# A change to a kernel

A Trainium2 kernel in raw Bass. Each change is traced through the code before it is run; then its result is given, and at the end why.

## The inputs

The reference program's inputs, by name, type and shape:

~~~text
x: float32 [16, 64, 512]
ctx_4096: float32 [16, 64, 512]
pos_BxS2: int32 [16, 64]
mask_BxSxS2_ik0: int32 [16, 64, 64]
L0_xattn_Wq: float32 [64, 64]
L0_xattn_bq: float32 [64]
L0_xattn_Wk: float32 [64, 64]
L0_xattn_bk: float32 [64]
L0_xattn_Wv: float32 [64, 64]
L0_xattn_bv: float32 [64]
L0_xattn_Wo: float32 [64, 64]
L0_xattn_bo: float32 [64]
L0_ffn_Wg: float32 [1376, 512]
L0_ffn_Wu: float32 [1376, 512]
L0_ffn_Wd: float32 [512, 1376]
L0_ffn_ag: float32 [1376]
L0_ffn_au: float32 [1376]
L0_ffn_ad: float32 [512]
L1_xattn_Wq: float32 [512, 4096]
L1_xattn_Wk: float32 [512, 1024]
L1_xattn_Wv: float32 [512, 1024]
L1_xattn_Wo: float32 [4096, 512]
L1_ffn_gate_w: float32 [512, 8]
L1_ffn_expert_w: float32 [8, 512, 512]
~~~

## The kernel

This version passes the check below. Parts that the changes do not touch are left out, as marked.

~~~python
from contextlib import ExitStack
import concourse.bass as bass
import numpy as np
from concourse import mybir
F32 = mybir.dt.float32
F32R = mybir.dt.float32r
I32 = mybir.dt.int32
U32 = mybir.dt.uint32
ALU = mybir.AluOpType
ACT = mybir.ActivationFunctionType
AX_X = mybir.AxisListType.X
P = 128
BATCH, SEQ, E = 16, 64, 512
TT = BATCH * SEQ // P
EC = E // P
EPS = 1e-5
WARM_UP = 7
WH, WD, WIN = 8, 8, 16
BLK = 16
KEYS = 2 * BLK
PAD = WIN // 2
UNIT_T = 128
UNITS_PER_TILE = E // UNIT_T
# ... lines 24 to 26 left out
GRP = HEADS // KVH
QC = GRP * HD
KVC = 2 * HD
MAX_POS, THETA = 512, 10000.0
MASKED = -1e9
EXPERTS = 8
# ... lines 33 to 40 stand in the diff
    c[:, C_ID:C_HM] = np.eye(P)
    c[:, C_HM:C_HH] = (p[:, None] % SEQ) // WD == np.arange(WH)
    c[:, C_HH:C_BAND] = (p[:, None] % (SEQ // 2)) // WD == np.arange(WH // 2)
    j, t = np.arange(KEYS), p % BLK
    inside = (j[None] >= t[:, None]) & (j[None] < t[:, None] + WIN)
    c[:, C_BAND:C_IOTA] = np.where(inside, 0.0, -1e30)
    e = np.arange(EXPERTS)
    c[:, C_IOTA:C_BASE] = e
# ... lines 49 to 55 stand in the diff
def rotary_table():
    inv = (1.0 / np.float32(THETA) ** (np.arange(0, HD, 2, dtype=np.float32) / np.float32(HD))).astype(np.float32)
    f = np.arange(MAX_POS, dtype=np.float32)[:, None] * inv[None]
    return np.concatenate([np.cos(f), np.cos(f), np.sin(f), -np.sin(f)], -1).astype(np.float32)
def live(n, total):
    return not isinstance(n, int) or 0 <= n < total
# ... lines 62 to 76 left out
def views(room, *sizes):
    ends = np.cumsum(sizes).tolist()
    return [room[:, end - size:end] for end, size in zip(ends, sizes)]
def allocator(nc, stack):
    def sb(name, shape, dt=F32):
        return stack.enter_context(nc.sbuf_tensor(name, shape, dt))
    def sem(name):
        return stack.enter_context(nc.semaphore(name))
    return sb, sem
def norm_stats(nc, vec, src, tiles, stats, mv, veps, sem_stats, sem_aggr, sem_veps, loaded=None):
# ... lines 87 to 95 left out
    nc.vector.tensor_scalar(veps[:, some], mv[:, some, 1], EPS, None, ALU.add).then_inc(sem_veps, 1)
class NormedRows:
# ... lines 98 to 101 left out
    def __init__(self, nc, sh, st, name, rows):
        sem = allocator(nc, st)[1]
        self.nc, self.sh = nc, sh
        self.stats, self.mv, self.veps, self.std, self.rstd, self.spare = sh.norm_buffers
        self.rows = rows
        (self.counted, self.aggregated, self.eps_added, self.rooted, self.inverted, self.normed, self.transposed,
         self.high_done, self.low_done) = (sem(name + x) for x in
# ... lines 109 to 122 left out
    def aggregate(self, vec, t, slot):
        one = slice(slot, slot + 1)
        self.nc.vector.bn_aggr(self.mv[:, slot, :], self.stats[:, slot, :]).then_inc(self.aggregated, 1)
        vec.wait_ge(self.aggregated, t + 1)
        self.nc.vector.tensor_scalar(self.veps[:, one], self.mv[:, one, 1], EPS, None, ALU.add).then_inc(self.eps_added, 1)
    def root(self, act, t, slot):
        one = slice(slot, slot + 1)
        act.wait_ge(self.eps_added, t + 1)
        self.nc.scalar.activation(self.std[:, one], self.veps[:, one], ACT.Sqrt).then_inc(self.rooted, 1)
    def normalise(self, vec, t, slot):
        one = slice(slot, slot + 1)
        vec.wait_ge(self.rooted, t + 1)
        self.nc.vector.reciprocal(self.rstd[:, one], self.std[:, one]).then_inc(self.inverted, 1)
        vec.wait_ge(self.inverted, t + 1)
        self.nc.vector.tensor_scalar(self.row(t, slot).unsqueeze(1), self.sh.X[:, bass.ds(t, 1), :], self.mv[:, one, 0],
                                     self.rstd[:, one], ALU.subtract, ALU.mult).then_inc(self.normed, 1)
# ... lines 139 to 146 left out
    def high(self, act, t, bank):
        act.wait_ge(self.transposed, t + 3)
        self.nc.scalar.activation(self.sh.NTh[:, :, t * P:(t + 1) * P], bank.rearrange("p (c n) -> p c n", c=EC),
                                  ACT.Copy).then_inc(self.high_done, 1)
# ... lines 151 to 184 left out
def window_attention(nc, sh, d, norm, ffn):
# ... lines 186 to 189 left out
    with ExitStack() as st:
        sb, sem = allocator(nc, st)
# ... lines 192 to 211 left out
        blank = sb("wa_blank", [P, E])
# ... lines 213 to 219 left out
        x_loaded, ctx_loaded = ([part for a, b in LOADS for part in [sem(f"wa_{x}{a}")] * (b - a)] for x in ("x", "ctx"))
# ... lines 221 to 223 left out
        S = {x: sem("wa_" + x) for x in names}
        with nc.Block() as block:
            @block.sync
            def _(sp):
                def load(dst, name, done, a, b):
                    sp.dma_start(dst[:, a:b, :], d[name][2 * a:2 * b, :, :].rearrange("(t b) s e -> (b s) t e", b=2)
                                 ).then_inc(done[a], 16)
                load(sh.X, "x", x_loaded, *LOADS[0])
                sp.dma_start(sh.const[:], d["consts"][:, :C_BASE]).then_inc(S["const_loaded"], 16)
# ... lines 233 to 235 left out
                load(sh.CTX, "ctx", ctx_loaded, *LOADS[0])
                load(sh.X, "x", x_loaded, *LOADS[1])
                load(sh.CTX, "ctx", ctx_loaded, *LOADS[1])
                sp.wait_ge(S["zeroed"], 2)
                sp.wait_ge(S["const_loaded"], 16)
# ... lines 241 to 248 stand in the diff
                for _ in range(WARM_UP):
                    nc.tensor.matmul(PJ, wT[:, 0, :], wT[:].rearrange("p a b -> p (a b)"), start=True, stop=True)
                pe.wait_ge(S["const_loaded"], 16)
                pe.wait_ge(S["loaded"], 128)
                for b2 in range(2):
# ... lines 254 to 259 left out
                def project_context(t, which, done):
                    ctx = sh.CTX[:, bass.ds(t, 1), :].rearrange("p a e -> p (a e)")
                    nc.tensor.matmul(PJ, wT[:, which, :], ctx, start=True, stop=True).then_inc(done, 1)
                def step(n, u, t):
                    q = u % 4
                    if live(t + 1, TT):
                        if q == 0:
                            if not isinstance(t, int) or t >= 0:
                                pe.wait_ge(S["v_ready"], t + 1)
                            if not isinstance(t, int) or t >= 2:
                                pe.wait_ge(norm.low_done, t - 1)
# ... lines 271 to 279 left out
                    if q == 3 and live(t - 2, TT - 1):
                        if live(t + 1, TT):
                            pe.wait_ge(S["v_ready"], t + 2)
                        else:
                            pe.wait_ge(norm.low_done, t - 1)
# ... lines 285 to 310 left out
                    if live(n, UNITS):
                        for g in range(2):
                            for i in range(4):
                                for b2 in range(2):
                                    rows = slice(b2 * SEQ, (b2 + 1) * SEQ)
# ... lines 316 to 338 left out
                    if live(m, UNITS):
                        for g in range(2):
                            for quarter in range(4):
                                for i in range(4):
                                    rows = slice(i * KEYS, (i + 1) * KEYS)
# ... lines 344 to 352 left out
            def _(vec):
                def statistics(k, tiles):
# ... lines 355 to 357 left out
                    nc.vector.reciprocal(rstd[:, some], std[:, some]).then_inc(S["rstd"], 1)
                    vec.wait_ge(S["rstd"], k)
                statistics(1, range(FIRST))
                vec.wait_ge(S["const_loaded"], 16)
# ... lines 362 to 367 left out
                def normalise(t, slot):
                    if not isinstance(t, int) or t >= 2:
                        vec.wait_ge(S["q_mm"], t - 1)
                    one = bass.ds(t, 1)
                    nc.vector.tensor_scalar(xn[:, slot:slot + 1, :], sh.X[:, one, :], mv[:, one, 0], rstd[:, one],
                                            ALU.subtract, ALU.mult).then_inc(S["normed"], 1)
                def add_bias(t, which, mm, dst, ready):
                    vec.wait_ge(S[mm], t + 1)
                    nc.vector.tensor_scalar(dst, PJ, bias[:, which:which + 1], None, ALU.add).then_inc(S[ready], 1)
# ... lines 377 to 379 left out
                def step(n, u, t):
# ... lines 381 to 387 left out
                    if live(m, UNITS):
                        vec.wait_ge(S["banded"], m + 1)
                        nc.vector.reduce_max(mx[:, w, :], sm[:, w, :, :], AX_X).then_inc(S["maxed"], 1)
# ... lines 391 to 403 left out
                    if q == 1 and live(t - 2, TT - 1):
                        norm.count(vec, t - 2, slot)
                        norm.await_count(vec, t - 2)
# ... lines 407 to 412 left out
                    if live(m, UNITS):
                        vec.wait_ge(S["exped"], m + 1)
                        nc.vector.reduce_sum(su[:, w, :], sm[:, w, :, :], AX_X).then_inc(S["summed"], 1)
                        vec.wait_ge(S["summed"], m + 1)
                        nc.vector.reciprocal(rc[:, w, :], su[:, w, :]).then_inc(S["recip"], 1)
# ... lines 418 to 433 left out
                    if live(m, UNITS):
# ... lines 435 to 437 left out
                        nc.vector.scalar_tensor_tensor(x, AO.rearrange("p (a e) -> p a e", a=1), bias[:, 3:4], x,
                                                       ALU.add, ALU.add).then_inc(S["x_added"], 1)
                    m = n - 4
                    if live(m, UNITS):
# ... lines 442 to 445 left out
                        for h in range(HH):
                            part = OH[:, :, h * 2 * BLK:(h + 1) * 2 * BLK]
                            if h == 0:
                                nc.vector.tensor_scalar(own, part, hh4[:, h:h + 1], None, ALU.mult).then_inc(S["selected"], 1)
                            else:
                                vec.wait_ge(S["selected"], (HH - 1) * m + h)
                                nc.vector.scalar_tensor_tensor(own, part, hh4[:, h:h + 1], own, ALU.mult,
                                                               ALU.add).then_inc(S["selected" if h < HH - 1 else "oh_copied"], 1)
# ... lines 454 to 460 left out
            def _(gp):
                nc.gpsimd.memset(wT[:], 0.0).then_inc(S["zeroed"], 1)
                nc.gpsimd.memset(blank[:], 0.0).then_inc(S["zeroed"], 1)
                nc.gpsimd.memset(ffn.agu, 0.0).then_inc(ffn.agu_zeroed, 1)
                for padded in (kp, vp):
                    nc.gpsimd.memset(padded[:, :, 0:PAD], 0.0).then_inc(S["padded"], 1)
                    nc.gpsimd.memset(padded[:, :, PAD + E:], 0.0).then_inc(S["padded"], 1)
                norm.give_credits(gp)
                gp.wait_ge(S["const_loaded"], 16)
                def step(n, u, t):
# ... lines 471 to 477 left out
                    if live(m, UNITS):
                        gp.wait_ge(S["recip"], m + 1)
                        s = sm[:, w, :, :]
                        nc.gpsimd.tensor_tensor(s, s, rc[:, w, :].unsqueeze(2).broadcast_to([P, 16, KEYS]),
                                                ALU.mult).then_inc(S["probs"], 1)
                    if live(n, UNITS):
                        gp.wait_ge(S["keyed"], n + 1)
                        s = sm[:, u % 4, :, :]
                        nc.gpsimd.tensor_tensor(s, s, band.unsqueeze(1).broadcast_to([P, 16, KEYS]),
                                                ALU.add).then_inc(S["banded"], 1)
                pipeline(gp, step, *STEPS)
            @block.scalar
            def _(act):
# ... lines 491 to 495 left out
                act.wait_ge(S["const_loaded"], 16)
                def step(n, u, t):
# ... lines 498 to 502 left out
                    if live(m, UNITS):
# ... lines 504 to 506 left out
                        nc.scalar.activation(vt[:, (u - 3) % 2, :, :].rearrange("p g x -> p (g x)"), VT,
                                             ACT.Copy).then_inc(S["vt_copied"], 1)
# ... lines 509 to 524 left out
                    if isinstance(n, int) and c < TT:
                        act.wait_ge(S["ct_tr"], c + 1)
                        nc.scalar.activation(sh.CTh[:, :, c * P:(c + 1) * P], CT[c % 2].rearrange("p (c n) -> p c n", c=EC),
                                             ACT.Copy).then_inc(S["ct_hi"], 1)
# ... lines 529 to 532 left out
class GatedInputs:
    SIZE = 7 * E + 2 * IT
    def __init__(self, nc, st, room, d):
        sem = allocator(nc, st)[1]
# ... lines 537 to 541 left out
        self.loaded = [sem("ff_loaded0"), sem("ff_loaded1")]
        self.agu_zeroed, self.scales = sem("ff_agu_zeroed"), sem("ff_scales")
    def load(self, sp, i, slot):
        w, done = width(i), self.loaded[slot]
        rows = bass.ds(i * P, w)
        sp.dma_start(self.graw[:w, slot, :], self.d["L0_Wg"][rows, :]).then_inc(done, 16)
# ... lines 548 to 561 left out
def gated_ffn(nc, sh, d, norm, ffn, next_norm, cross, spent):
    HALF = TT * P // 2
    STEPS = (0, 4, 10, IT + 2, 2, 2)
    with ExitStack() as st:
        sb, sem = allocator(nc, st)
# ... lines 567 to 577 left out
        T = [sh.PS[:, 0, :], sh.PS[:, 1, :]]
        G, U = sh.PS[:, 2, :], sh.PS[:, 3, :]
        D = sh.PS[:, 4:8, :]
        names = ("columns d_scaled g_tr u_tr d_tr g_hi u_hi d_hi g_split u_split d_split "
                 "g_mm u_mm silu gated h_hi h_split d_mm added").split()
        S = {x: sem("ff_" + x) for x in names}
# ... lines 584 to 807 left out
class CrossInputs:
    SPLITS = {10: (0, 1), 11: (2,), 12: (3,)}
    def __init__(self, nc, sh, st, d):
        sb, sem = allocator(nc, st)
        self.nc, self.sh, self.d = nc, sh, d
        self.raw = sb("ca_raw", [P, 2, QC])
# ... lines 814 to 884 left out
def cross_attention(nc, sh, d, norm, next_norm, cross):
# ... lines 886 to 889 left out
    with ExitStack() as st:
        sb, sem = allocator(nc, st)
        ident = sh.const[:, C_ID:C_HM]
        raw, kvraw, wq, cap, cosT, sinT = cross.raw, cross.kvraw, cross.wq, cross.cap, cross.cosT, cross.sinT
# ... lines 894 to 911 left out
        S = {x: sem("ca_" + x) for x in names}
# ... lines 913 to 923 left out
        with nc.Block() as block:
            @block.sync
            def _(sp):
# ... lines 927 to 938 left out
                for p in range(EC):
                    sp.wait_ge(S["w_split"], 8 * KVH - 1 + p)
                    sp.dma_start(raw[:, p % 2, :], d["experts"][0, p * P:(p + 1) * P, :]).then_inc(cross.raw_loaded[p % 2], 16)
# ... lines 942 to 952 left out
            def _(pe):
                def step(n, u, g):
                    past = not isinstance(n, int)
                    t, j = u % TT, u % 2
                    if live(n, UNITS):
# ... lines 958 to 969 left out
                        if not past and j == 0 and n < TT:
                            pe.wait_ge(norm.low_done, n + 3)
# ... lines 972 to 980 left out
                    rows, tiles, banks = rows_due(n)
# ... lines 982 to 1019 left out
                    if live(m, UNITS):
# ... lines 1021 to 1023 left out
                        for b2 in range(2):
                            rows = slice(b2 * SEQ, (b2 + 1) * SEQ)
# ... lines 1026 to 1030 left out
            def _(act):
# ... lines 1032 to 1038 left out
                def step(n, u, g):
                    past = not isinstance(n, int)
                    rows, tiles, banks = rows_due(n)
# ... lines 1042 to 1055 left out
                    if live(n, UNITS):
# ... lines 1057 to 1062 left out
                        nc.scalar.activation(V[:, u % 4, :], KV[:, HD:], ACT.Copy).then_inc(S["kv_copied"], 1)
                    m = n - 3
                    if live(m, UNITS):
# ... lines 1066 to 1068 left out
                        nc.scalar.activation(pT, PP, ACT.Copy).then_inc(S["pp_copied"], 1)
# ... lines 1070 to 1091 left out
            def _(vec):
                norm.await_credits(vec)
# ... lines 1094 to 1096 left out
                def step(n, u, g):
                    past = not isinstance(n, int)
                    t, j = u % TT, u % 2
                    rows, tiles, banks = rows_due(n)
                    if tiles:
                        if n == UNITS:
                            rows.await_credits(vec)
# ... lines 1104 to 1108 left out
                    if live(m, UNITS):
                        vec.wait_ge(S["exped"], m + 1)
                        nc.vector.reduce_sum(su[:, w, :], sm[:, w, :, :], AX_X).then_inc(S["summed"], 1)
                        vec.wait_ge(S["summed"], m + 1)
                        nc.vector.reciprocal(rc[:, w, :], su[:, w, :]).then_inc(S["recip"], 1)
# ... lines 1114 to 1122 left out
                    if live(m, UNITS):
                        vec.wait_ge(S["o_mm"], m + 1)
                        x = sh.X[:, (t - 5) % TT, :]
                        nc.vector.tensor_tensor(x, x, O, ALU.add).then_inc(S["added"], 1)
# ... lines 1127 to 1143 left out
                    if live(m, UNITS):
# ... lines 1145 to 1148 left out
                        nc.vector.scalar_tensor_tensor(
                            s.rearrange("p (h b) k -> p h (b k)", h=2), SC.rearrange("p (h k) -> p h k", h=2), HD ** -0.5,
                            cap[:, (t - 2) % TT, :].unsqueeze(1).broadcast_to([P, 2, P]),
                            ALU.mult, ALU.min).then_inc(S["capped"], 1)
                        vec.wait_ge(S["capped"], m + 1)
                        nc.vector.reduce_max(mx[:, w, :], s, AX_X).then_inc(S["maxed"], 1)
# ... lines 1155 to 1158 left out
            def _(gp):
# ... lines 1160 to 1175 left out
                def step(n, u, g):
# ... lines 1177 to 1179 left out
                    if live(m, UNITS):
                        gp.wait_ge(S["recip"], m + 1)
                        s = sm[:, w, :, :]
                        nc.gpsimd.tensor_tensor(s, s, rc[:, w, :].unsqueeze(2).broadcast_to([P, 4, SEQ]),
                                                ALU.mult).then_inc(S["probs"], 1)
                    if past or n != 0:
                        weights_low(n, u, g)
                    if live(n, UNITS):
# ... lines 1188 to 1191 left out
                        if not past and n == 2:
                            gp.wait_ge(norm.transposed, TT + 2)
                        parts = [x[:, 0:2 * PAIR].rearrange("p (m b q) -> p m b q", m=2, b=4) for x in (xc, xs)]
                        last = nc.gpsimd.tensor_tensor(qT[:, slot, j, :, :].rearrange("p b (m q) -> p m b q", m=2),
                                                       *parts, ALU.add)
                        if j == 1:
                            last = nc.gpsimd.tensor_tensor(kT[:, slot, :], xc[:, 2 * PAIR:], xs[:, 2 * PAIR:], ALU.add)
                        last.then_inc(S["roped"], 1)
                    m, w = n - 2, u % 2
                    if live(m, UNITS):
                        gp.wait_ge(S["maxed"], m + 1)
                        s = sm[:, w, :, :]
                        nc.gpsimd.tensor_tensor(s, s, mx[:, w, :].unsqueeze(2).broadcast_to([P, 4, SEQ]),
# ... lines 1205 to 1207 left out
                        weights_low(n, u, g)
                for p in range(EC):
                    gp.wait_ge(S["kv_hi"], p + 1)
                    low(split_source(p - EC, p - EC + 2 * TT, 0)[0]).then_inc(S["kv_split"], 1)
                first_wo_low(range(2))
                pipeline(gp, step, 0, *STEPS[1:])
# ... lines 1214 to 1226 stand in the diff
        xr, yr = (x.rearrange("p (a e) -> p a e", e=E) for x in views(sh.room, XR * E, YR * E))
        lg = sb("rf_lg", [P, TT, EXPERTS])
        top = sb("rf_top", [P, TT, EXPERTS])
        at = sb("rf_at", [P, TT, EXPERTS], U32)
        atf = sb("rf_atf", [P, TT, 2])
        pick = sb("rf_pick", [P, TT, 2, EXPERTS])
        both = sb("rf_both", [P, TT, EXPERTS])
        sofar = sb("rf_sofar", [P, EXPERTS])
        rank = sb("rf_rank", [P, TT, EXPERTS])
# ... lines 1236 to 1242 stand in the diff
        over = sb("rf_over", [P, EXPERTS, EXPERTS])
        tiles_of, ends = sb("rf_tiles_of", [P, EXPERTS]), sb("rf_ends", [P, EXPERTS])
        upsum = sb("rf_upsum", [P, EXPERTS, EXPERTS])
        passed = sb("rf_passed", [P, SLOT_TILES, EXPERTS - 1])
        before = sb("rf_before", [P, SLOT_TILES, EXPERTS - 1])
        expert, ahead, row = (sb("rf_" + x, [P, SLOT_TILES]) for x in ("expert", "ahead", "row"))
        in_ring = sb("rf_in_ring", [P, SLOT_TILES])
        plan_f = sb("rf_plan_f", [P, 3, SLOT_TILES])
        plan = sb("rf_plan", [P, 3, SLOT_TILES], I32)
        free_f = sb("rf_free_f", [P, EXPERTS])
        free_at = sb("rf_free_at", [P, EXPERTS], I32)
        T = [sh.PS[:, 0, :], sh.PS[:, 1, :]]
        LG, RK = ([sh.PS[:, first + step, 0:TT * EXPERTS].rearrange("p (t e) -> p t e", e=EXPERTS) for step in (0, 2)]
                  for first in (2, 3))
        TOTAL = sh.PS[:, 6, 0:EXPERTS]
# ... lines 1258 to 1264 stand in the diff
        S = {x: sem("rf_" + x) for x in names}
        with nc.Block() as block:
            @block.sync
            def _(sp):
                sp.dma_start(table[:], d["consts"][:, C_BASE:C_END]).then_inc(S["table_loaded"], 16)
                for k in range(EC, CHUNKS):
                    if k >= EC + RAW:
                        sp.wait_ge(S["w_split"], k - RAW + 1)
# ... lines 1273 to 1279 stand in the diff
            def place(e):
                return e % RING
            def raw_turn(k):
                return 16 * ((k - EC) // RAW + 1)
            @block.tensor
            def _(pe):
                def logits(tiles):
                    for t in tiles:
# ... lines 1288 to 1292 left out
                def ranks(tiles):
                    some = slice(tiles[0], tiles[-1] + 1)
                    pe.wait_ge(S["merged"], some.stop if tiles is EARLY else TT + 1)
                    nc.tensor.matmul(RK[tiles is LATE][:, some, :], tri, both[:, some, :], start=True, stop=False)
                    if tiles is LATE:
                        nc.tensor.matmul(RK[tiles is LATE][:, some, :], one, sofar[:].unsqueeze(1).broadcast_to([P, len(tiles), EXPERTS]),
# ... lines 1299 to 1308 left out
                pe.wait_ge(norm.low_done, TT + 1)
# ... lines 1310 to 1314 left out
                def turn(j):
                    pe.wait_ge(row_loaded[j % XR], 16 * (j // XR + 1))
# ... lines 1317 to 1321 left out
                pe.wait_ge(S["planned"], 1)
                turn(0)
                for j in range(SLOT_TILES):
# ... lines 1325 to 1329 left out
                    if j >= 4:
                        pe.wait_ge(S["y_copied"], j - 3)
                    pe.wait_ge(S["w_split"], need)
                    place_of = slice(j % TT * P, (j % TT + 1) * P)
                    for c in range(EC):
                        hi, lo = (W[:, bass.ds(at_ring, 1), part, c, :].rearrange("p a n -> p (a n)") for part in range(2))
                        last = mm3(nc, D[:, j % 4, :], sh.NTh[:, c, place_of], sh.NTl[:, c, place_of], hi, lo,
                                   c == 0, c == EC - 1)
                    last.then_inc(S["d_mm"], 1)
            @block.scalar
            def _(act):
                def expert_high(e):
                    for p in range(EC):
                        k = e * EC + p
                        act.wait_ge(raw_loaded[k % RAW], raw_turn(k))
                        nc.scalar.activation(W[:, place(e), 0, p, :], raw[:, k % RAW, :], ACT.Copy).then_inc(S["w_hi"], 1)
                def fetch(j):
                    act.wait_ge(S["planned"], 1)
                    if j >= XR:
                        act.wait_ge(S["x_tr"], j - XR + 1)
# ... lines 1350 to 1355 stand in the diff
                    norm.root(act, t, t % 2)
                for t in LATE:
                    norm.high(act, t, T[t % 2])
                for e in (1, 2, 3):
                    expert_high(e)
                act.wait_ge(S["weighed"], 1)
                nc.scalar.activation(e2[:], e2[:], ACT.Exp).then_inc(S["weighed"], 1)
                act.wait_ge(S["scattered"], 32 * TT)
                for j in range(XR):
                    fetch(j)
                for j in range(SLOT_TILES):
                    act.wait_ge(S["x_tr"], j + 1)
                    if j >= TT:
                        act.wait_ge(S["d_mm"], j - TT + 2)
                    nc.scalar.activation(sh.NTh[:, :, j % TT * P:(j % TT + 1) * P], T[j % 2].rearrange("p (c n) -> p c n", c=EC),
# ... lines 1371 to 1379 stand in the diff
                def expert_low(e):
                    for p in range(EC):
                        k = e * EC + p
                        gp.wait_ge(S["w_hi"], k - EC + 1)
                        nc.gpsimd.tensor_tensor(W[:, place(e), 1, p, :], raw[:, k % RAW, :], W[:, place(e), 0, p, :].bitcast(F32),
                                                ALU.subtract).then_inc(S["w_split"], 1)
                def scatter(tiles):
                    gp.wait_ge(S["slot_ready"], 1 if tiles is EARLY else 2)
                    for t in tiles:
                        for k in range(2):
                            gp.indirect_dma_start(d["slots"], bass.IndirectOffsetOnAxis(ap=slot[:, t, k:k + 1], axis=0),
                                                  norm.rows[t], None).then_inc(S["scattered"], 16)
                nc.gpsimd.memset(spare[:, 0:1], 0.0).then_inc(S["w_split"], EC)
                nc.gpsimd.memset(spare[:, 1:2], 0.0).then_inc(S["d_mm"], 1)
# ... lines 1394 to 1398 left out
                for e in range(RING, EXPERTS):
                    gp.wait_ge(S["planned"], 1)
                    done = gp.value_load(free_at[0:1, e - RING:e - RING + 1], min_val=1, max_val=SLOT_TILES + 1)
                    gp.wait_ge(S["d_mm"], done)
                    gp.sem_inc(S["planned"])
                    for p in range(EC):
                        k = e * EC + p
# ... lines 1406 to 1421 stand in the diff
                    some = slice(tiles[0], tiles[-1] + 1)
                    n = len(tiles)
                    vec.wait_ge(S["lg_mm"], some.stop)
                    nc.vector.tensor_copy(lg[:, some, :], LG[tiles is LATE][:, some, :]).then_inc(S["chain"], 1)
                    vec.wait_ge(S["chain"], counted + 1)
# ... lines 1427 to 1432 left out
                    nc.vector.tensor_copy(atf[:, some, :], at[:, some, 0:2]).then_inc(S["chain"], 1)
                    vec.wait_ge(S["chain"], counted + 2)
                    nc.vector.tensor_tensor(pick[:, some], iota.unsqueeze(1).unsqueeze(1).broadcast_to([P, n, 2, EXPERTS]),
                                            atf[:, some, :].unsqueeze(3).broadcast_to([P, n, 2, EXPERTS]),
                                            ALU.is_equal).then_inc(S["chain"], 1)
                    vec.wait_ge(S["chain"], counted + 3)
                    nc.vector.tensor_tensor(both[:, some, :], pick[:, some, 0, :], pick[:, some, 1, :], ALU.add
                                            ).then_inc(S["merged"], n)
                def give_slots(tiles, counted, turn):
# ... lines 1442 to 1444 left out
                    nc.vector.tensor_tensor(rank[:, some, :], RK[tiles is LATE][:, some, :], base.unsqueeze(1).broadcast_to([P, n, EXPERTS]),
                                            ALU.add).then_inc(S["chain"], 1)
# ... lines 1447 to 1451 left out
                    nc.vector.reduce_sum(slotf[:, some, :], placed[:, some], AX_X).then_inc(S["chain"], 1)
                    vec.wait_ge(S["chain"], counted + 3)
                    nc.vector.tensor_copy(slot[:, some, :], slotf[:, some, :]).then_inc(S["slot_ready"], 1)
# ... lines 1455 to 1458 left out
                nc.vector.reduce_sum(sofar[:], both[:, 0:TT - 2, :].rearrange("p t e -> p e t"), AX_X).then_inc(S["merged"], 1)
# ... lines 1460 to 1464 left out
                nc.vector.tensor_tensor(e2[:], top[:, :, 1], top[:, :, 0], ALU.subtract).then_inc(S["weighed"], 1)
# ... lines 1466 to 1470 left out
                nc.vector.tensor_tensor(over[:], tall(TOTAL, EXPERTS), wide(step_row, EXPERTS), ALU.is_gt).then_inc(S["chain"], 1)
                vec.wait_ge(S["chain"], 13)
                nc.vector.reduce_sum(tiles_of[:], over[:], AX_X).then_inc(S["chain"], 1)
                vec.wait_ge(S["chain"], 14)
                nc.vector.tensor_tensor(upsum[:], upto, wide(tiles_of[:], EXPERTS), ALU.mult).then_inc(S["chain"], 1)
                vec.wait_ge(S["chain"], 15)
                nc.vector.reduce_sum(ends[:], upsum[:], AX_X).then_inc(S["chain"], 1)
# ... lines 1478 to 1480 left out
                nc.vector.tensor_scalar(free_f[:], ends[:], 1.0, None, ALU.add).then_inc(S["chain"], 1)
                vec.wait_ge(S["chain"], 18)
                nc.vector.tensor_tensor(before[:], passed[:], wide(tiles_of[:, 0:EXPERTS - 1], SLOT_TILES), ALU.mult
                                        ).then_inc(S["chain"], 1)
                nc.vector.reduce_sum(expert[:], passed[:], AX_X).then_inc(S["chain"], 1)
                nc.vector.tensor_copy(free_at[:], free_f[:]).then_inc(S["chain"], 1)
                vec.wait_ge(S["chain"], 21)
                nc.vector.reduce_sum(ahead[:], before[:], AX_X).then_inc(S["chain"], 1)
                nc.vector.tensor_scalar(in_ring[:], expert[:], float(RING), -float(RING), ALU.is_ge, ALU.mult).then_inc(S["chain"], 1)
                nc.vector.tensor_scalar(plan_f[:, 1, :], expert[:], float(EC), float(EC), ALU.mult, ALU.add).then_inc(S["chain"], 1)
                vec.wait_ge(S["chain"], 24)
                nc.vector.tensor_tensor(plan_f[:, 0, :], expert[:], in_ring[:], ALU.add).then_inc(S["chain"], 1)
                nc.vector.tensor_tensor(row[:], tile_no, ahead[:], ALU.subtract).then_inc(S["chain"], 1)
                vec.wait_ge(S["chain"], 26)
                nc.vector.tensor_scalar(row[:], row[:], float(P), None, ALU.mult).then_inc(S["chain"], 1)
                vec.wait_ge(S["chain"], 27)
                nc.vector.scalar_tensor_tensor(plan_f[:, 2, :], expert[:], float(CAP), row[:], ALU.mult, ALU.add
                                               ).then_inc(S["chain"], 1)
                vec.wait_ge(S["chain"], 28)
                nc.vector.tensor_scalar(plan_f[:, 2, :], plan_f[:, 2, :], float(EXPERTS * CAP - P), None, ALU.min
                                        ).then_inc(S["chain"], 1)
# ... lines 1502 to 1549 stand in the diff
        sh = Shared()
        sh.X = st.enter_context(nc.sbuf_tensor("X", [P, TT, E], F32))
        sh.const = st.enter_context(nc.sbuf_tensor("const", [P, C_BASE], F32))
        sh.PS = st.enter_context(nc.psum_tensor("PS", [P, 8, 512], F32))
        sh.NTh, sh.NTl, sh.CTh, sh.CTl = (
            st.enter_context(nc.sbuf_tensor(x, [P, EC, TT * P], F32R)) for x in ("NTh", "NTl", "CTh", "CTl"))
        d["slots"], d["outs"] = (nc.dram_tensor(x, (rows, E), F32).ap()
                                 for x, rows in (("slots", EXPERTS * CAP), ("outs", SLOT_TILES * P)))
        sh.norm_buffers = NormedRows.buffers(allocator(nc, st)[0])
        sh.qT = st.enter_context(nc.sbuf_tensor("qT", [P, 4 * E], F32))
        norm1, norm2 = (NormedRows(nc, sh, st, name, views(sh.qT, E, E, E, E)[2:]) for name in ("n1", "n2"))
        sh.room = st.enter_context(nc.sbuf_tensor("room", [P, GatedInputs.SIZE], F32))
        ffn = GatedInputs(nc, st, sh.room, d)
        with nc.sbuf_tensor("CTX", [P, TT, E], F32) as sh.CTX:
            spent = window_attention(nc, sh, d, norm1, ffn)
        sh.W = st.enter_context(nc.sbuf_tensor("W", [P, RING, 2, EC, E], F32R))
        cross = CrossInputs(nc, sh, st, d)
        q_rows = views(sh.qT, E, E, E, E)
        norm3 = NormedRows(nc, sh, st, "n3", q_rows[:2] + views(cross.cosT, E, E) + views(cross.sinT, E, E) + q_rows[2:])
# ... lines 1569 to 1593 left out
~~~

## The check

Each version is built for the chip and then run in the instruction-level simulator with its race detector on. The run must end, and the outputs must be finite and agree with the reference within bounds. A version can fail by a data race, a semaphore race, a deadlock, NaN or inf, wrong values, a read of memory that it has not written, or a refusal by the build. The simulator fills memory that was never written with NaN and refuses most reads of bytes that still belong to an earlier tile.

## Change 1, to the kernel above

~~~diff
--- before.py
+++ after.py
@@ -33,8 +33,9 @@
 CAP = BATCH * SEQ
 SLOT_TILES = 2 * CAP // P + EXPERTS - 1
 RING = 4
-(C_ID, C_HM, C_HH, C_BAND, C_IOTA, C_BASE, C_STEP, C_LE, C_TILE, C_TRI, C_ONE, C_END) = np.cumsum(
-    [0, P, WH, WH // 2, KEYS, EXPERTS, EXPERTS, EXPERTS, EXPERTS * EXPERTS, SLOT_TILES, P, P]).tolist()
+YR = 3
+(C_ID, C_HM, C_HH, C_BAND, C_IOTA, C_BASE, C_STEP, C_LE, C_TILE, C_TURN, C_TRI, C_ONE, C_END) = np.cumsum(
+    [0, P, WH, WH // 2, KEYS, EXPERTS, EXPERTS, EXPERTS, EXPERTS * EXPERTS, SLOT_TILES, SLOT_TILES + 1, P, P]).tolist()
 def shape_constants():
     c = np.zeros((P, C_END), np.float32)
     p = np.arange(P)
@@ -49,7 +50,8 @@
     c[:, C_BASE:C_STEP] = CAP * e
     c[:, C_STEP:C_LE] = P * e
     c[:, C_LE:C_TILE] = (e[None] <= e[:, None]).reshape(-1)
-    c[:, C_TILE:C_TRI] = np.arange(SLOT_TILES)
+    c[:, C_TILE:C_TURN] = np.arange(SLOT_TILES)
+    c[:, C_TURN:C_TRI] = np.arange(SLOT_TILES + 1).reshape(-1, YR).T.reshape(-1)
     c[:, C_TRI:C_ONE] = p[:, None] < p[None]
     c[:, C_ONE:C_END] = 1.0
     return c
@@ -241,8 +243,10 @@
                 for e in range(EXPERTS):
                     sp.dma_start(d["slots"][e * CAP:(e + 1) * CAP, :].rearrange("(a p) e -> p a e", p=P),
                                  blank[:].unsqueeze(1).broadcast_to([P, CAP // P, E])).then_inc(S["const_loaded"], 16)
+                sp.dma_start(d["outs"].rearrange("(a p) e -> p a e", p=P),
+                             blank[:].unsqueeze(1).broadcast_to([P, SLOT_TILES, E])).then_inc(S["const_loaded"], 16)
                 ffn.first_loads(sp)
-                sp.wait_ge(S["const_loaded"], 16 + 16 * EXPERTS)
+                sp.wait_ge(S["const_loaded"], 32 + 16 * EXPERTS)
             @block.tensor
             def _(pe):
                 pe.wait_ge(S["zeroed"], 1)
@@ -1214,13 +1218,15 @@
 def routed_ffn(nc, sh, d, norm, cross):
     EARLY, LATE = range(TT - 2), range(TT - 2, TT)
     CHUNKS = EXPERTS * EC
-    XR, YR, RAW = 3, 3, 4
+    XR, RAW = 3, 4
+    HELD = TT + RAW
     with ExitStack() as st:
         sb, sem = allocator(nc, st)
         W, gw = sh.W, cross.gw
         iota = sh.const[:, C_IOTA:C_BASE]
         table = sb("rf_table", [P, C_END - C_BASE])
-        base, step_row, upto, tile_no, tri, one = views(table, EXPERTS, EXPERTS, EXPERTS * EXPERTS, SLOT_TILES, P, P)
+        base, step_row, upto, tile_no, turn_no, tri, one = views(
+            table, EXPERTS, EXPERTS, EXPERTS * EXPERTS, SLOT_TILES, SLOT_TILES + 1, P, P)
         upto = upto.rearrange("p (a b) -> p a b", a=EXPERTS)
         ident = sh.const[:, C_ID:C_HM]
         raw = sb("rf_raw", [P, RAW, E])
@@ -1236,7 +1242,14 @@
         placed = sb("rf_place", [P, TT, 2, EXPERTS])
         slotf = sb("rf_slotf", [P, TT, 2])
         slot = sb("rf_slot", [P, TT, 2], I32)
-        out_slot = sb("rf_out_slot", [P, TT, 2], I32)
+        ordered = sb("rf_ordered", [P, 2, TT])
+        out_slot = sb("rf_out_slot", [P, 2, TT], I32)
+        low_first = sb("rf_low_first", [P, 2, TT])
+        part_wt = sb("rf_part_wt", [P, 2, 2, TT])
+        use_wt = sb("rf_use_wt", [P, 2, TT])
+        sooner = sb("rf_sooner", [P, 2, SLOT_TILES + 1])
+        stores_f = sb("rf_stores_f", [P, 2 * YR])
+        stores = sb("rf_stores", [P, 2 * YR], I32)
         spare = sb("rf_spare", [P, 2])
         e2, s2 = sb("rf_e2", [P, TT]), sb("rf_s2", [P, TT])
         wt = sb("rf_wt", [P, 2, TT])
@@ -1258,7 +1271,8 @@
         D = sh.PS[:, 4:8, :]
         raw_loaded = [sem(f"rf_raw{x}") for x in range(RAW)]
         row_loaded = [sem(f"rf_row{x}") for x in range(XR)]
-        fetched = [sem(f"rf_fetched{x}") for x in range(RAW)]
+        fetched = [sem(f"rf_fetched{x}") for x in range(HELD)]
+        held = norm.rows + [raw[:, x, :] for x in range(RAW)]
         kept = [sem(f"rf_kept{x}") for x in range(YR)]
         names = ("lg_mm found merged rank_mm slot_ready scattered chain weighed planned w_hi w_split x_tr x_hi x_lo d_mm "
                  "y_copied stored combined table_loaded").split()
@@ -1273,7 +1287,7 @@
                     e, p = k // EC, k % EC
                     sp.dma_start(raw[:, k % RAW, :], d["experts"][e, p * P:(p + 1) * P, :]).then_inc(raw_loaded[k % RAW], 16)
                 for t in range(TT):
-                    sp.wait_ge(S["combined"], 2 * t + 2)
+                    sp.wait_ge(S["combined"], TT + t + 1)
                     sp.dma_start(d["out"][2 * t:2 * t + 2, :, :].rearrange("b s e -> (b s) e"),
                                  sh.X[:, t, :]).then_inc(S["stored"], 16)
                 sp.wait_ge(S["stored"], 16 * TT)
@@ -1350,6 +1364,10 @@
                     start = act.value_load(plan[0:1, 2, j:j + 1], min_val=0, max_val=EXPERTS * CAP - P)
                     act.dma_start(xr[:, j % XR, :], d["slots"][bass.ds(start, P), :]).then_inc(row_loaded[j % XR], 16)
                 def keep(j):
+                    act.wait_ge(S["d_mm"], j + 2)
+                    if j >= YR:
+                        act.wait_ge(kept[j % YR], 16 * (j // YR))
+                    nc.scalar.activation(yr[:, j % YR, :], D[:, j % 4, :], ACT.Copy).then_inc(S["y_copied"], 1)
                     act.wait_ge(S["y_copied"], j + 1)
                     act.dma_start(d["outs"][j * P:(j + 1) * P, :], yr[:, j % YR, :]).then_inc(kept[j % YR], 16)
                 for t in LATE:
@@ -1371,9 +1389,8 @@
                                          ACT.Copy).then_inc(S["x_hi"], 1)
                     if j + XR < SLOT_TILES:
                         fetch(j + XR)
-                    if j >= 2:
-                        keep(j - 2)
-                keep(SLOT_TILES - 2)
+                    if j >= 1:
+                        keep(j - 1)
                 keep(SLOT_TILES - 1)
             @block.gpsimd
             def _(gp):
@@ -1406,16 +1423,18 @@
                         gp.wait_ge(raw_loaded[k % RAW], raw_turn(k))
                         nc.gpsimd.tensor_copy(W[:, place(e), 0, p, :], raw[:, k % RAW, :]).then_inc(S["w_hi"], 1)
                     expert_low(e)
-                for j in range(SLOT_TILES - YR, SLOT_TILES):
-                    gp.wait_ge(kept[j % YR], 16 * (j // YR + 1))
                 gp.wait_ge(S["slot_ready"], 3)
-                for t in range(TT):
-                    for k in range(2):
-                        n = 2 * t + k
-                        if n >= RAW:
-                            gp.wait_ge(S["combined"], n - RAW + 1)
-                        gp.indirect_dma_start(raw[:, n % RAW, :], None, d["outs"],
-                                              bass.IndirectOffsetOnAxis(ap=out_slot[:, t, k:k + 1], axis=0)).then_inc(fetched[n % RAW], 16)
+                for k in range(2):
+                    for x in range(YR):
+                        done = gp.value_load(stores[0:1, YR * k + x:YR * k + x + 1], min_val=16, max_val=16 * (SLOT_TILES // YR + 1))
+                        gp.wait_ge(kept[x], done)
+                        gp.sem_inc(S["planned"])
+                    for t in range(TT):
+                        n = k * TT + t
+                        if n >= HELD:
+                            gp.wait_ge(S["combined"], n - HELD + 1)
+                        gp.indirect_dma_start(held[n % HELD], None, d["outs"],
+                                              bass.IndirectOffsetOnAxis(ap=out_slot[:, k, t:t + 1], axis=0)).then_inc(fetched[n % HELD], 16)
             @block.vector
             def _(vec):
                 def choose(tiles, counted, found):
@@ -1502,48 +1521,63 @@
                 vec.wait_ge(S["chain"], 29)
                 nc.vector.tensor_copy(plan[:], plan_f[:]).then_inc(S["planned"], 1)
                 def compact_slots():
+                    nc.vector.tensor_tensor(sooner[:], turn_no.unsqueeze(1).broadcast_to([P, 2, SLOT_TILES + 1]),
+                                            ends[:, EXPERTS - 2:].unsqueeze(2).broadcast_to([P, 2, SLOT_TILES + 1]), ALU.is_lt
+                                            ).then_inc(S["chain"], 1)
+                    vec.wait_ge(S["chain"], 30)
+                    nc.vector.reduce_sum(stores_f[:], sooner[:].rearrange("p a (x i) -> p (a x) i", x=YR), AX_X).then_inc(S["chain"], 1)
                     nc.vector.tensor_tensor(ends[:], ends[:], tiles_of[:], ALU.subtract).then_inc(S["chain"], 1)
-                    vec.wait_ge(S["chain"], 30)
+                    vec.wait_ge(S["chain"], 32)
+                    nc.vector.tensor_scalar(stores_f[:], stores_f[:], 16.0, None, ALU.mult).then_inc(S["chain"], 1)
                     nc.vector.scalar_tensor_tensor(ends[:], ends[:], float(P), base, ALU.mult, ALU.subtract).then_inc(S["chain"], 1)
-                    vec.wait_ge(S["chain"], 31)
+                    vec.wait_ge(S["chain"], 34)
+                    nc.vector.tensor_copy(stores[:], stores_f[:]).then_inc(S["chain"], 1)
                     nc.vector.tensor_tensor(rank[:], rank[:], wide(ends[:], TT), ALU.add).then_inc(S["chain"], 1)
-                    vec.wait_ge(S["chain"], 32)
+                    vec.wait_ge(S["chain"], 36)
                     nc.vector.tensor_tensor(placed[:], pick[:], rank[:].unsqueeze(2).broadcast_to([P, TT, 2, EXPERTS]), ALU.mult
                                             ).then_inc(S["chain"], 1)
-                    vec.wait_ge(S["chain"], 33)
+                    vec.wait_ge(S["chain"], 37)
                     nc.vector.reduce_sum(slotf[:], placed[:], AX_X).then_inc(S["chain"], 1)
-                    vec.wait_ge(S["chain"], 34)
-                    nc.vector.tensor_copy(out_slot[:], slotf[:]).then_inc(S["slot_ready"], 1)
-                def copy_out(j):
-                    vec.wait_ge(S["d_mm"], j + 2)
-                    if j >= YR:
-                        vec.wait_ge(kept[j % YR], 16 * (j // YR))
-                    nc.vector.tensor_copy(yr[:, j % YR, :], D[:, j % 4, :]).then_inc(S["y_copied"], 1)
+                    vec.wait_ge(S["chain"], 38)
+                    nc.vector.tensor_tensor(ordered[:, 0, :], slotf[:, :, 0], slotf[:, :, 1], ALU.min).then_inc(S["chain"], 1)
+                    nc.vector.tensor_tensor(ordered[:, 1, :], slotf[:, :, 0], slotf[:, :, 1], ALU.max).then_inc(S["chain"], 1)
+                    nc.vector.tensor_tensor(low_first[:, 0, :], slotf[:, :, 0], slotf[:, :, 1], ALU.is_lt).then_inc(S["chain"], 1)
+                    nc.vector.tensor_tensor(low_first[:, 1, :], slotf[:, :, 0], slotf[:, :, 1], ALU.is_gt).then_inc(S["chain"], 1)
+                    vec.wait_ge(S["chain"], 42)
+                    nc.vector.tensor_copy(out_slot[:], ordered[:]).then_inc(S["slot_ready"], 1)
+                def weigh():
+                    vec.wait_ge(S["weighed"], 2)
+                    nc.vector.tensor_scalar(s2[:], e2[:], 1.0, None, ALU.add).then_inc(S["chain"], 1)
+                    vec.wait_ge(S["chain"], 43)
+                    nc.vector.reciprocal(wt[:, 0, :], s2[:]).then_inc(S["chain"], 1)
+                    vec.wait_ge(S["chain"], 44)
+                    nc.vector.tensor_tensor(wt[:, 1, :], e2[:], wt[:, 0, :], ALU.mult).then_inc(S["chain"], 1)
+                    vec.wait_ge(S["chain"], 45)
+                    nc.vector.tensor_tensor(part_wt[:, 0], low_first[:], wt[:, 0:1, :].broadcast_to([P, 2, TT]), ALU.mult
+                                            ).then_inc(S["chain"], 1)
+                    for k in range(2):
+                        nc.vector.tensor_tensor(part_wt[:, 1, k, :], low_first[:, 1 - k, :], wt[:, 1, :], ALU.mult
+                                                ).then_inc(S["chain"], 1)
+                    vec.wait_ge(S["chain"], 48)
+                    nc.vector.tensor_tensor(use_wt[:], part_wt[:, 0], part_wt[:, 1], ALU.add).then_inc(S["chain"], 1)
                 for j in range(SLOT_TILES):
                     vec.wait_ge(S["x_hi"], j + 1)
                     tok = slice(j % TT * P, (j % TT + 1) * P)
                     nc.vector.tensor_tensor(sh.NTl[:, :, tok], T[j % 2].rearrange("p (c n) -> p c n", c=EC),
                                             sh.NTh[:, :, tok].bitcast(F32), ALU.subtract).then_inc(S["x_lo"], 1)
-                    if j:
-                        copy_out(j - 1)
                     if j == 3:
                         compact_slots()
-                copy_out(SLOT_TILES - 1)
-                vec.wait_ge(S["weighed"], 2)
-                nc.vector.tensor_scalar(s2[:], e2[:], 1.0, None, ALU.add).then_inc(S["chain"], 1)
-                vec.wait_ge(S["chain"], 35)
-                nc.vector.reciprocal(wt[:, 0, :], s2[:]).then_inc(S["chain"], 1)
-                vec.wait_ge(S["chain"], 36)
-                nc.vector.tensor_tensor(wt[:, 1, :], e2[:], wt[:, 0, :], ALU.mult).then_inc(S["chain"], 1)
-                vec.wait_ge(S["chain"], 37)
-                for t in range(TT):
-                    x = sh.X[:, t, :]
-                    for k in range(2):
-                        n = 2 * t + k
-                        vec.wait_ge(fetched[n % RAW], 16 * (n // RAW + 1))
+                    if j == 4:
+                        weigh()
+                vec.wait_ge(S["chain"], 49)
+                for k in range(2):
+                    for t in range(TT):
+                        n = k * TT + t
+                        x = sh.X[:, t, :]
+                        vec.wait_ge(fetched[n % HELD], 16 * (n // HELD + 1))
                         if k:
-                            vec.wait_ge(S["combined"], n)
-                        nc.vector.scalar_tensor_tensor(x, raw[:, n % RAW, :], wt[:, k, t:t + 1], x, ALU.mult, ALU.add
+                            vec.wait_ge(S["combined"], t + 1)
+                        nc.vector.scalar_tensor_tensor(x, held[n % HELD], use_wt[:, k, t:t + 1], x, ALU.mult, ALU.add
                                                        ).then_inc(S["combined"], 1)
 def two_layers_kernel(nc, d):
     with ExitStack() as st:
~~~

### Trace

1. Hunks in order.
- Constants: `YR = 3` global; new column block `C_TURN` of `SLOT_TILES + 1` columns.
- `shape_constants`: fills `C_TURN:C_TRI` with a transposed arange.
- Window attention, sync: new DMA `blank` → `d["outs"]` on `const_loaded`; final wait becomes `32 + 16 * EXPERTS`.
- `routed_ffn`: `HELD = TT + RAW`; `turn_no` view of `table`.
- New tiles `ordered`, `low_first`, `part_wt`, `use_wt`, `sooner`, `stores_f`, `stores`; `out_slot` becomes `[P, 2, TT]`.
- `fetched` grows to 12 semaphores; `held = norm.rows + raw`.
- Output store waits `combined >= TT + t + 1`.
- `keep(j)` on ScalarE takes over the copy `D` → `yr`; it is called as `keep(j - 1)`.
- GpSimd: static `kept` waits replaced by loaded counts; gathers ordered k then t, into `held`.
- VectorE: `copy_out` removed; `compact_slots` extended; `weigh` moved to j == 4; combine loop reordered.

2. Numbers. TT = 8, EC = 4, CAP = 1024, SLOT_TILES = 16 + 7 = 23, HELD = 12. `arange(24).reshape(-1, 3).T` is [0,3,..,21 | 1,4,..,22 | 2,5,..,23], so `(x i)` with x = 3, i = 8 holds the tiles of ring slot x. The `views` sizes follow the new cumsum order. SBUF grows by well under 2 KiB per partition; the total cannot be formed from the printed lines.

3. Blank DMA. It follows `sp.wait_ge(S["zeroed"], 2)`, so `blank` is written. It follows `sp.wait_ge(S["const_loaded"], 16)`, so value 16 is still met by the constants alone. Total 16 + 128 + 16 = 160 = 32 + 128, matching the final wait. All 2944 rows of `outs` are written before `routed_ffn`.

4. `chain` counts. `plan` copy follows wait 29. `sooner` 30; reduce 31 and `ends` subtract 32, wait 32; 33, 34, wait 34; 35, 36, wait 36; 37; 38; four ops 42. `weigh`: 43, 44, 45, then 46 to 48, `use_wt` 49, waited before the combine. Every wait equals the full count issued so far. Does the `ends` subtract overtake `sooner`'s read of `ends`? `wait_ge(S["chain"], 30)` closes it. `stores` (35) is complete at wait 36, before `slot_ready` reaches 3, which GpSimd awaits before its `value_load`.

5. Store counts. `ends` is the inclusive tile sum. `sooner[a]` counts tiles below `ends[6]` (k = 0) or `ends[7]` (k = 1) in ring slot x. A token's lower slot belongs to its lower expert, at most expert 6, so it lies below `ends[6] * P`; the upper lies below `ends[7] * P`. Expert 7 takes at most 1024 rows, so `ends[6] >= 8` and each count is at least 2, above `min_val=16`. `kept[x]` reaches 128, 128, 112; with `ends[7] <= 23`, slot 2 counts at most tiles 2..20, 7 of them, so 112 is reachable. No wait hangs here.

6. `keep` on ScalarE. `d_mm` starts at 1, so `d_mm >= j + 2` means tile j's matmuls finished. Trip j = 1: x_hi(1), fetch(4), keep(0). PE tile 0 needs x_lo(0), which depends on x_hi(0), issued earlier. PE at j = 4 waits `y_copied >= 1`, given by keep(0). Last: keep(21) at j = 22, then keep(22) waits `d_mm >= 24`. `yr` reuse: `kept[j % 3] >= 16 * (j // 3)`; one DMA per slot is in flight. Bank `D[j % 4]` is rewritten only after `y_copied >= j - 3`. Both orders hold.

7. Gather destinations. n = 0..7 write `norm.rows[0..7]`. Scatter reads of them ended: ScalarE waits `scattered >= 256` before fetch(0), and keeps follow that. n = 8..11 write `raw[0..3]`, whose last readers are GpSimd's `tensor_copy` and subtract for expert 7. Does anything order that DMA after them? `need` is 4·expert + 4; a tile of expert 7 waits `w_split >= 32`, and the k = 1 waits cover the keep of tile `ends[7] - 1`. With expert 7 holding a token, the chain closes; the line defining `need` is left out. n = 12..15 wait `combined >= n - 11`, reusing rows 0..3. VectorE waits `fetched[n % 12] >= 16 * (n // 12 + 1)`: 16 for n = 0..11, 32 for n = 12..15. Sync's wait `9 + t` matches n = 8 + t.

8. Removed block: the GpSimd waits on `kept` for j = 20, 21, 22, values 112, 128, 128. They ordered every `keep` store before any gather, and also ensured all `outs` stores were complete before the kernel ended. Now the k = 0 gathers start once tiles below `ends[6]` are kept. Example: ends[6] = 17, ends[7] = 20: waits are 96, 96, 80, covering tiles 0..16. Gathers n = 0..7 then read `d["outs"]` while ScalarE still issues `act.dma_start(d["outs"][j * P:(j + 1) * P, :], ...)` for j = 17..22. The k = 1 gathers wait through tile 19 and run beside stores 20..22.

9. Is that an overlap of bytes? Rows read are `ordered[:, 0]` below 17·128 and `ordered[:, 1]` below 20·128; the concurrent stores write rows from 2176 and 2560 up. The rows moved are disjoint. The operand named is the whole `d["outs"]`; whether the detector tracks indexed rows or the whole pattern, the Trainium skill does not say. The scatter offers a printed comparison only in part: sixteen scatters into `d["slots"]` run unordered with each other on one whole-tensor operand, and EARLY and LATE are not separated, yet that version passes, which fits tracking by row. The new blanking of `outs` leaves no byte of the whole source unwritten.

10. Semaphore side. Can `kept[x] >= done` be met by different increments? The next store on slot x is issued only after ScalarE waits for the previous full 16, so each multiple of 16 has one meaning. `gp.sem_inc(S["planned"])` adds six increments; waits on `planned >= 1` by ScalarE in fetch and by PE come after the first increment from VectorE, which all GpSimd increments follow through `gp.wait_ge(S["planned"], 1)`. `y_copied` and `combined` each have one incrementing engine. Stores above `ends[7]` are never awaited on GpSimd; ScalarE awaits up to tile 19. Their data is unused.

11. Weights. `use_wt[0] = lt·wt0 + gt·wt1`, `use_wt[1] = gt·wt0 + lt·wt1`; two distinct experts give distinct slots, so exactly one of lt, gt is 1. The lower slot gets its own weight. `weighed >= 2` at j == 4 is given by the Exp before ScalarE's loop. The combine starts after x_lo(22), and `combined >= t + 1` orders the two updates of `X[:, t]`. All new operands are SBUF on VectorE; ScalarE may read PSUM.

12. Weighing. Counts, reuse orders and values close. The riskiest new access is the k = 0 gather from `outs` beside later `keep` stores; `gp.wait_ge(kept[x], done)` orders every row it reads, and the rest are disjoint. A race report is possible if the footprint is the whole tensor; unawaited tail stores are a lesser risk. The forecast is a pass.

Verdict before the run: it passes the check (chance of passing: 62 in 100).

### Result

The version failed with a semaphore race.

~~~text
SemaphoreRace: The program ends on core 0 but no engine of the core is ordered after these semaphore increments. Wait for each on core 0 before the program ends (a plain Pool drain also waits for Pool's own DMAs):
  semaphore $247 rf_kept0: Activation (I-11975) (incremented it to 128)
  semaphore $248 rf_kept1: Activation (I-11980) (incremented it to 128)
  semaphore $249 rf_kept2: Activation (I-11967) (incremented it to 112)
~~~

## Trying a fix

Step 8 found it: the removed waits also ended the `keep` stores. The message's 128 on `rf_kept0`, 128 on `rf_kept1` and 112 on `rf_kept2` are tiles 21, 22 and 20. ScalarE should await these totals after its last store, leaving the early gathers free.

~~~diff
--- before.py
+++ after.py
@@ -1393,4 +1393,6 @@
                         keep(j - 1)
                 keep(SLOT_TILES - 1)
+                for j in range(SLOT_TILES - YR, SLOT_TILES):
+                    act.wait_ge(kept[j % YR], 16 * (j // YR + 1))
             @block.gpsimd
             def _(gp):
~~~

The loop waits for 112, 128 and 128 on slots 2, 0 and 1, exactly the totals of 7, 8 and 8 stores, so it orders all three named increments before the program ends and cannot hang. All the stores are already issued there, and nothing on ScalarE follows. The patch leaves the gathers beside later stores into `d["outs"]`. A pass is likely. Chance of passing: 82 in 100.

The patched version passed the check.

The run confirms that waits for the final counts on ScalarE close the reported fault; it says nothing of a chip, where the patched version was not run. The patch cures the fault: the program now cannot end before the last `keep` stores have landed. It gives up no part of the change, since the `k = 0` gathers may still start beside later stores. The printed code shows that nothing follows on ScalarE only within this block, because the end of `two_layers_kernel` is left out.

## Why change 1 failed

The rule is in the message: when the program ends, some engine of the core must be ordered after each DMA's semaphore increment. Before the change, `gp.wait_ge(kept[j % YR], 16 * (j // YR + 1))` for j = 20, 21, 22 gave that order. The Trainium skill's "DMA: Bandwidth & Descriptors" says that only the full count means the data has landed, and these waits asked for it.

The trace in hindsight. Step 8 saw the loss: the removed waits "also ensured all `outs` stores were complete before the kernel ended". It then followed only the gather overlap. Step 10 closed the matter with "Stores above `ends[7]` are never awaited on GpSimd; ScalarE awaits up to tile 19. Their data is unused." It assumed that unused data needs no completion wait, and step 12 ranked it as "a lesser risk".

Step 5 had the final counts. The highest static waits left on slots 0, 1 and 2 are 112, 112 and 96, which end at tiles 18, 19 and 17. The stores of tiles 20 to 22 are therefore uncovered wherever `ends[7]` does not reach them. The kernel ends its output stores with a full wait, `sp.wait_ge(S["stored"], 16 * TT)`.

The whole-tensor race feared in steps 9 and 12 was not reported. The patched version keeps those gathers and passes, which settles only the simulator.

To carry over. When a change replaces static waits on a DMA's completion semaphore with data-dependent ones, compare each semaphore's final count with the highest wait that every input reaches. The checker requires some engine of the core to be ordered after the last increment before the program ends, even where the data is never read.
